# A change to a kernel

A Trainium2 kernel in raw Bass. Each change is traced through the code before it is run; then its result is given, and at the end why.

## The inputs

The reference program's inputs, by name, type and shape:

~~~text
x: float32 [2048, 256]
adj: float32 [2048, 2048]
L0_gnn_W_neigh: float32 [256, 256]
L0_gnn_b_neigh: float32 [256]
L0_gnn_W_self: float32 [256, 256]
L0_gnn_b_self: float32 [256]
L0_ffn_Wg: float32 [256, 8]
L0_ffn_bg: float32 [8]
L0_ffn_W1: float32 [8, 256, 1024]
L0_ffn_b1: float32 [8, 1024]
L0_ffn_W2: float32 [8, 1024, 256]
L0_ffn_b2: float32 [8, 256]
~~~

## The kernel

This version passes the check below. Parts that the changes do not touch are left out, as marked.

~~~python
from contextlib import ExitStack
import concourse.bass as bass
from concourse import mybir
F32 = mybir.dt.float32
F32R = mybir.dt.float32r
BF16 = mybir.dt.bfloat16
I32 = mybir.dt.int32
U32 = mybir.dt.uint32
ALU = mybir.AluOpType
ACT = mybir.ActivationFunctionType
AX = mybir.AxisListType
Rows = bass.IndirectOffsetOnAxis
P = 128
EPS = 1e-5
TOPK = 2
SLOT = 2 * P
NOWHERE = float(1 << 20)
def gnn_moe_kernel(nc, x, adj_t, wn_t, ws_t, b_neigh, b_self, wg, bg, w12, b1_t, b2, out):
    N, D = x.shape
    E, F = b1_t.shape[0], b1_t.shape[1] * b1_t.shape[2]
    T = N // P
    DC = D // P
    FC = F // P
    G1 = D + 2
    HALF = N // 2
    WW = DC * F + FC * D
    WCH = WW // 4
    MAIN = 2 * SLOT
    FIXED = E * (MAIN // SLOT)
    EARLY = 2
    SEEN = T - 6
    FIRST_SLOTS = [(h, e) for h in range(MAIN // SLOT) for e in range(EARLY)]
    MORE = (N + SLOT - MAIN) // P
    OVER = max(min(e * MORE, (TOPK * N + EARLY * SLOT - e * MAIN + e * (P - 1)) // P) for e in range(1, E + 1))
    TURNS = (OVER + 1) // 2
    SOON = 3
    NS = 2 * TURNS + 2
    RING = 4
    RW = D + 4
    TOKEN, DROP, FIRST = D, D + 1, D + 2
    assert T % RING == 0 and T >= 3 * RING and DC == 2 and FC % 2 == 0 and WCH == F
    CAP = N + SLOT + MAIN
    rows = nc.dram_tensor("rows", (E * CAP, RW), F32, kind="Internal").ap()
    with ExitStack() as ctx:
        def sb(name, shape, dt=F32):
            return ctx.enter_context(nc.sbuf_tensor(name, shape, dt))
        def sem(name):
            return ctx.enter_context(nc.semaphore(name))
        def sems(name, n=2):
            return [sem(f"{name}{j}") for j in range(n)]
        ident = sb("ident", [P, P])
        upper = sb("upper", [P, P], BF16)
        wa = sb("wa", [P, 2, WW // 2], F32R)
        ones = sb("ones", [P, P], BF16)
        iota_e = sb("iota_e", [P, E])
        tokens = sb("tokens", [P, T])
        row_no = sb("row_no", [P, MAIN // P])
        wg_sb = sb("wg_sb", [P, DC, E])
        bg_sb = sb("bg_sb", [P, E])
        bias_n = sb("bias_n", [P, D])
        bias_s = sb("bias_s", [P, D])
        bias = sb("bias", [P, D])
        x_sb = sb("x_sb", [P, T, D])
        self_sb = sb("self_sb", [P, T, D])
        stats = sb("stats", [P, T, 6])
        mv = sb("mv", [P, T, 2])
        ln = sb("ln", [P, 4, T])
        hn = sb("hn", [P, 2, D])
        adj_raw = sb("adj_raw", [P, 2, N])
        split = sb("split", [P, max(4 * WW, T * (G1 + D) + 4 * N)], F32R)
        zt = sb("zt", [P, 4 * D], F32R)
        x1 = sb("x1", [P, 2, D])
        xt = sb("xt", [P, D])
        zr = sb("zr", [P, RING, RW])
        ztf = sb("ztf", [P, D])
        sm = sb("sm", [P, 16])
        lg = sb("lg", [P, E])
        top = sb("top", [P, 2, 8])
        top_i = sb("top_i", [P, 2, 8], U32)
        hot = sb("hot", [P, TOPK, E])
        hot_pos = sb("hot_pos", [P, TOPK, E])
        mask = sb("mask", [P, 2, E], BF16)
# ... lines 83 to 91 left out
        more = sb("more", [P, E, MORE])
# ... lines 93 to 130 left out
        def adj_split(b, part):
            at = T * (G1 + D) + (2 * b + part) * N
            return split[:, at:at + N]
        def w_half(v, part, layer):
            if v == 0 and layer == 0:
                return wa[:, part, :]
            at = T * (G1 + D) + part * (WW // 2) if v == 0 else (2 * part + layer) * (WW // 2)
            return split[:, at:at + WW // 2]
        def w_chunk(v, part, c):
            return w_half(v, part, c // 2)[:, c % 2 * WCH:c % 2 * WCH + WCH]
        gw_raw = y_c[:].rearrange("p b j d -> p (b j d)").rearrange("p (c f) -> p c f", c=DC)
        gw_hi = h_hi[:, 0:FC // 2, :].rearrange("p a t -> p (a t)").rearrange("p (c f) -> p c f", c=DC)
        gw_lo = h_hi[:, FC // 2:FC, :].rearrange("p a t -> p (a t)").rearrange("p (c f) -> p c f", c=DC)
        both = ctx.enter_context(nc.psum_tensor("both", [P, 2, 512], F32))
        bank = [both[:, j, :] for j in range(2)] + [ctx.enter_context(nc.psum_tensor(f"bank{j}", [P, 512], F32)) for j in range(2, 8)]
        x_in = sems("x_in", 4)
        gw_in, bias_in = sem("gw_in"), sem("bias_in")
        consts = sem("consts")
        ones_ready = sem("ones_ready")
        dve_own = sem("dve_own")
        var_all, std_all = sem("var_all"), sem("std_all")
        gw_split = sem("gw_split")
        hn_ready, ht_ps, ht_hi, ht_lo = sem("hn_ready"), sem("ht_ps"), sem("ht_hi"), sem("ht_lo")
        gs_ps, g_hi_ready, g_done = sem("gs_ps"), sem("g_hi_ready"), sem("g_done")
        adj_in = sems("adj_in")
        adj_hi, adj_lo = sem("adj_hi"), sem("adj_lo")
        acc_done, acc_read = sem("acc_done"), sem("acc_read")
        var_ready, std_ready, z_ready = sem("var_ready"), sem("std_ready"), sem("z_ready")
        x1_out = sems("x1_out")
        zt_r_ps, zt_r_sb, logit_ps = sem("zt_r_ps"), sem("zt_r_sb"), sem("logit_ps")
        mask_ready, rank_ps, slot_ready = sem("mask_ready"), sem("rank_ps"), sem("slot_ready")
        route = sem("route")
        hot_used = sem("hot_used")
        tail_ready = sem("tail_ready")
        row_out = [sems(f"row_out{r}_") for r in range(RING)]
        table_own = sem("table_own")
# ... lines 167 to 178 left out
        passed = {e: sem(f"passed_{e}") for e in ("sp", "pool", "dve")}
        NQ = FC // 2
        RELUS = [2 + 6 * (q // 2) + 4 * (q % 2) for q in range(NQ)]
        CHOICE = 4
        LN2 = 8
        def chunked(ap, n):
            return ap if n == SLOT else ap.rearrange("p (c t) -> p c t", t=SLOT)[:, :, 0:n]
        def hidden_bank(s, q):
            return bank[2] if isinstance(s, int) and s == 0 and q == NQ - 1 else bank[2 + q]
        def settle(eng, name):
            eng.sem_inc(passed[name], 1)
        def turns_of(eng):
            eng.wait_ge(table_ready, 1)
            return eng.value_load(turns_i[0:1, 0:1], min_val=0, max_val=TURNS)
        def each_turn(eng, turns, turn):
            with eng.Fori(0, SOON) as k:
                with eng.If(k < turns):
                    turn(k)
            with eng.If(turns > SOON):
                with eng.Fori(SOON, TURNS) as k:
                    with eng.If(k < turns):
                        turn(k)
        with nc.Block() as block:
            @block.sync
            def _(sp):
                x_v = x.rearrange("(t p) d -> p t d", p=P)
                for j in range(4):
                    sp.dma_start(x_sb[:, 4 * j:4 * j + 4, :], x_v[:, 4 * j:4 * j + 4, :]).then_inc(x_in[j], 16)
                sp.dma_start(gw_raw[:, :, 0:D], wn_t.rearrange("(c p) f -> p c f", p=P)).then_inc(gw_in, 16)
                sp.dma_start(gw_raw[:, :, D:2 * D], ws_t.rearrange("(c p) f -> p c f", p=P)).then_inc(gw_in, 16)
                sp.dma_start(bias_n[:], b_neigh[None, :].to_broadcast([P, D])).then_inc(bias_in, 16)
                sp.dma_start(bias_s[:], b_self[None, :].to_broadcast([P, D])).then_inc(bias_in, 16)
                sp.dma_start(wg_sb[:], wg.rearrange("(c p) e -> p c e", p=P)).then_inc(bias_in, 16)
                sp.dma_start(bg_sb[:], bg[None, :].to_broadcast([P, E])).then_inc(bias_in, 16)
                for b in range(2):
                    sp.dma_start(adj_raw[:, b, :], adj_t[b]).then_inc(adj_in[b], 16)
                for c in range(4):
                    sp.dma_start(w_raw[:, c * WCH:c * WCH + WCH], w12[0][:, c * WCH:c * WCH + WCH]).then_inc(w_in[c], 16)
                for e in range(EARLY):
                    sp.dma_start(b1_sb[:, e, :], b1_t[e]).then_inc(b_in[e], 16)
                    sp.dma_start(b2_sb[:, e, :], b2[e:e + 1, :].to_broadcast([P, D])).then_inc(b_in[e], 16)
                sp.wait_ge(consts, 1)
                for e in range(EARLY):
                    sp.dma_start(rows[e * CAP:e * CAP + MAIN, :].rearrange("(j p) w -> p j w", p=P),
                                 zeros[:, None, :].to_broadcast([P, MAIN // P, RW])).then_inc(first_fill, 16)
                for b in range(2):
                    sp.wait_ge(adj_lo, 2 * b + 2)
                    sp.dma_start(adj_raw[:, b, :], adj_t[2 + b]).then_inc(adj_in[b], 16)
                def store(i, b):
                    sp.wait_ge(z_ready, i + 1)
                    sp.dma_start(out[bass.ds(i * P, P), :], x1[:, b, :]).then_inc(x1_out[b], 16)
                with sp.Fori(0, T // 2 - 2) as k:
                    for b in range(2):
                        store(2 * k + b, b)
                        sp.wait_ge(adj_lo, 4 * k + 2 * b + 6)
                        sp.dma_start(adj_raw[:, b, :], adj_t[bass.ds(2 * k + b + 4, 1)].rearrange("a p n -> (a p) n")).then_inc(adj_in[b], 16)
                def load_rows(b, at, n=SLOT):
                    sp.dma_start(zg[:, b, 0:n // P, :], rows[bass.ds(at, n), :].rearrange("(j p) w -> p j w", p=P)).then_inc(row_in[b], 16)
                def fill_after(e):
                    at = sp.value_load(fill_at[0:1, e:e + 1], min_val=0, max_val=E * CAP - MAIN)
                    sp.dma_start(rows[bass.ds(at, MAIN), :].rearrange("(j p) w -> p j w", p=P),
                                 zeros[:, None, :].to_broadcast([P, MAIN // P, RW])).then_inc(fill_out, 16)
                def load_weights(c, v, e):
                    hold(w_lo_ready, 4 * v - 3 + c)
                    cols = slice(c * WCH, c * WCH + WCH)
                    sp.dma_start(w_raw[:, cols], w12[bass.ds(e, 1)].rearrange("a p n -> (a p) n")[:, cols]).then_inc(w_in[c], 16)
                def load_biases(v, e):
                    sp.dma_start(b1_sb[:, v, :], b1_t[bass.ds(e, 1)].rearrange("a p n -> (a p) n")).then_inc(b_in[v], 16)
                    sp.dma_start(b2_sb[:, v, :], b2[bass.ds(e, 1), :].to_broadcast([P, D])).then_inc(b_in[v], 16)
                def first_row(u):
                    return sp.value_load(tab[0:1, 1, bass.ds(u, 1)], min_val=0, max_val=E * CAP - SLOT)
                def expert(u):
                    return sp.value_load(tab[0:1, 0, bass.ds(u, 1)], min_val=0, max_val=E - 1)
                def hold(s, value):
                    sp.wait_ge(s, value)
                    settle(sp, "sp")
                def rows_free(s):
                    hold(zt_ps, s + 1)
                    hold(kept_ready, s + 1)
                    hold(coef_step, 3 * s + 3)
                def main_rows(s):
                    h, e = FIRST_SLOTS[s] if s < len(FIRST_SLOTS) else (s % 2, s // 2)
                    load_rows(s % 2, e * CAP + h * SLOT)
# ... lines 262 to 352 left out
            def _(pool):
# ... lines 354 to 373 left out
                pool.iota(row_no[:], [[P, MAIN // P]], base=0, channel_multiplier=1, allow_small_or_imprecise_dtypes=True)
                pool.iota(tokens[:], [[P, T]], base=0, channel_multiplier=1, allow_small_or_imprecise_dtypes=True).then_inc(consts, 1)
                pool.wait_ge(consts, 1)
                pool.affine_select(ident[:], ident[:], [[-1, P]], ALU.not_equal, 1.0, base=0, channel_multiplier=1)
# ... lines 378 to 381 left out
                def scatter(i, r, k):
                    pool.wait_ge(tail_ready, i + 1)
                    pool.wait_ge(slot_ready, i + 1)
                    settle(pool, "pool")
                    for c in range(TOPK):
                        pool.indirect_dma_start(rows, Rows(slot_i[:, r, c:c + 1], 0), zr[:, r, :],
                                                None).then_inc(row_out[r][c], 16)
# ... lines 389 to 393 left out
                def keep(b, n, limit):
                    m = limit.shape[-1]
                    pool.wait_ge(row_in[b], 16 * n)
                    pool.tensor_tensor(kept[:, b, None, 0:m], zg[:, b, None, 0:m, TOKEN].bitcast(I32), limit,
                                       ALU.add).then_inc(kept_ready, 1)
                def add(s, b, n, limit, m=2):
                    for j in range(2):
                        pool.wait_ge(y_added[j], 16 * (s if j < m else FIXED))
                    keep(1 - b, n, limit)
                    pool.wait_ge(kept_ready, s + 1)
                    pool.wait_ge(y_ready, 2 * s + 2)
                    settle(pool, "pool")
                    for j in range(m):
                        pool.indirect_dma_start(out, Rows(kept[:, b, j:j + 1], 0), y_c[:, b, j, :], None,
                                                bounds_check=N - 1, oob_is_err=False,
                                                compute_op=ALU.add).then_inc(y_added[j], 16)
                pool.wait_ge(past_ready, 1)
                keep(0, 1, past[:, 0:1, :])
                for s in range(FIXED):
                    if s == FIXED - 1:
                        turns = turns_of(pool)
                    add(s, s % 2, (s + 1) // 2 + 1, past[:, s + 1:s + 2, :] if s < FIXED - 1 else past_u[:, 0:1, :])
                def turn(k):
                    for b in range(2):
                        u = 2 * k + b
                        add(u + FIXED, b, k + b + FIXED // 2 + 1, past_u[:, bass.ds(u + 1, 1), :], 1)
                each_turn(pool, turns, turn)
            @block.scalar
            def _(act):
                act.wait_ge(ones_ready, 1)
                act.activation(warm[:, 0:1], ones[:, 0:1], ACT.Sqrt)
                act.wait_ge(gw_in, 32)
                act.activation(gw_hi[:], gw_raw[:], ACT.Copy).then_inc(gw_split, 1)
                act.wait_ge(var_all, 1)
                act.activation(ln[:, 1, :], ln[:, 0, :], ACT.Sqrt).then_inc(std_all, 1)
                def rows_high(i, b):
                    act.wait_ge(ht_ps, i + 1)
                    act.activation(zt[:, 2 * D * b:2 * D * b + D], bank[b][:, 0:D], ACT.Copy).then_inc(ht_hi, 1)
                def features_high(i, b):
                    act.wait_ge(gs_ps, i + 1)
                    act.activation(g_hi[:, bass.ds(i, 1), 0:D], bank[2 + b][:, None, 0:D], ACT.Copy).then_inc(g_hi_ready, 1)
                def high(i, b, half, k):
                    act.wait_ge(adj_in[b], 16 * k + 16)
                    cols = slice(half * HALF, half * HALF + HALF)
                    act.activation(adj_split(b, 0)[:, cols], adj_raw[:, b, cols], ACT.Copy).then_inc(adj_hi, 1)
                rows_high(0, 0)
                with act.Fori(0, T // 2 - 1) as k:
                    for b in range(2):
                        rows_high(2 * k + b + 1, 1 - b)
                        features_high(2 * k + b, b)
                rows_high(T - 1, 1)
                for half, i in enumerate((T - 2, T - 1)):
                    high(0, 0, half, 0)
                    features_high(i, i % 2)
                def root(i):
                    act.wait_ge(var_ready, i + 1)
                    act.activation(sm[:, 4:5], mv[:, 0, 1:2], ACT.Sqrt, bias=eps[:]).then_inc(std_ready, 1)
                def logits_in(i):
                    act.wait_ge(zt_r_ps, i + 1)
                    act.activation(ztf[:], bank[6][:, 0:D], ACT.Copy).then_inc(zt_r_sb, 1)
                def tail(i, r, k):
                    b = r % 2
                    act.wait_ge(mask_ready, i + 1)
                    for c in range(TOPK):
                        act.wait_ge(row_out[r][c], 16 * k)
                    act.activation(zr[:, r, TOKEN:TOKEN + 1].bitcast(I32), tokens[:, bass.ds(i, 1)], ACT.Copy)
                    act.activation(zr[:, r, FIRST:FIRST + 1], top_i[:, b, 0:1], ACT.Copy)
                    act.activation(zr[:, r, DROP:DROP + 1], top[:, b, 0:1], ACT.Identity, scale=-1.0,
                                   bias=top[:, b, 1:2]).then_inc(tail_ready, 1)
                for half in range(2):
                    high(1, 1, half, 0)
                for i in range(2):
# ... lines 466 to 470 left out
                    root(i)
                def turn(i, r, k, tailed=True):
                    act.wait_ge(acc_done, i + 1)
                    high(i + 2, r % 2, 0, 2 * k + r // 2 + 1)
                    logits_in(i - 1)
                    high(i + 2, r % 2, 1, 2 * k + r // 2 + 1)
                    root(i)
                    if tailed:
                        tail(i - 2, (r + 2) % RING, k if r >= 2 else k - 1)
# ... lines 480 to 486 left out
                def high_w(v, c, n):
                    act.wait_ge(w_in[c], 16 * n)
                    act.activation(w_chunk(v, 0, c), w_raw[:, c * WCH:c * WCH + WCH], ACT.Copy).then_inc(w_hi_ready, 1)
                def high_z(s, n):
                    act.wait_ge(zt_ps, s + 1)
                    act.activation(chunked(zt[:, 0:2 * D], n), chunked(bank[6][:], n), ACT.Copy).then_inc(zt_hi_ready, 1)
                def drop(s, b, rows_n, n):
                    act.wait_ge(row_in[b], 16 * rows_n)
                    if not isinstance(s, int) or s >= 1:
                        act.wait_ge(coef_step, 3 * s)
                    act.activation(ex[:, 0:n // P], zg[:, b, 0:n // P, DROP], ACT.Exp).then_inc(ex_ready, 1)
                def relu(s, q, v, n):
                    act.wait_ge(hid_ps, NQ * s + q + 1)
                    if not isinstance(s, int) or s > 0 or q >= 2:
                        act.wait_ge(hid_lo, NQ * s + q - 1)
                    for c in range(2):
                        source = hidden_bank(s, q)[:, c * SLOT:c * SLOT + n]
                        bias = b1_sb[:, v, 2 * q + c:2 * q + c + 1]
                        act.activation(h_raw[:, q % 2, c * SLOT:c * SLOT + n], source, ACT.Relu, bias=bias).then_inc(hid_relu, 1)
                        if q % 2:
                            act.activation(h_hi[:, 2 * q + c, 0:n], source, ACT.Relu, bias=bias).then_inc(hid_relu, 1)
                def slot(s, b, v, rows_n, biases_n, chunks, weights_n, n=SLOT):
                    drop(s, b, rows_n, n)
# ... lines 510 to 523 left out
                def results(s, b, m):
                    act.wait_ge(y_biased, s + 1)
                    act.wait_ge(coef_step, 3 * s + 3)
                    if not isinstance(s, int) or s >= 2:
                        act.wait_ge(y_added[0], 16 * s - 16)
                        act.wait_ge(y_added[1], 16 * s - 16 if m == 2 else 16 * FIXED)
                    for j in range(m):
                        act.activation(y_c[:, b, j, :], y_b[:, j * D:j * D + D], ACT.Copy,
                                       scale=coef[:, b, j:j + 1]).then_inc(y_ready, 2 // m)
                def pair(k):
                    for v in range(2):
                        for h in range(2):
                            slot(4 * k + 2 * v + h, h, v, 2 * k + v + 1, k + 1, (2 * h, 2 * h + 1), 2 * k + v + 2)
# ... lines 537 to 568 left out
                    pair(k)
                results(FIXED - 1, 1, 2)
                turns = turns_of(act)
                def turn(k):
                    for b in range(2):
                        slot(2 * k + b + FIXED, b, b, k + FIXED // 2 + 1, k + E // 2 + 1, (0, 1, 2, 3), 2 * k + b + E + 2, P)
                    results(2 * k + FIXED + 1, 1, 1)
                each_turn(act, turns, turn)
            @block.vector
            def _(dve):
                own = [0]
                def link(ins):
                    own[0] += 1
                    ins.then_inc(dve_own, 1)
                    dve.wait_ge(dve_own, own[0])
                for j in range(4):
                    dve.wait_ge(x_in[j], 16)
                    for t in range(4 * j, 4 * j + 4):
                        last = dve.bn_stats(stats[:, t, :], x_sb[:, t, :])
                    if j > 0:
                        for t in range(4 * j - 4, 4 * j):
                            dve.bn_aggr(mv[:, t, :], stats[:, t, :])
                    link(last)
                for t in range(T - 4, T):
                    last = dve.bn_aggr(mv[:, t, :], stats[:, t, :])
                link(last)
                dve.tensor_scalar(ln[:, 0, :], mv[:, :, 1], EPS, None, ALU.add).then_inc(var_all, 1)
                dve.wait_ge(std_all, 1)
                link(dve.reciprocal(ln[:, 1, :], ln[:, 1, :]))
                link(dve.tensor_tensor(ln[:, 2, :], ln[:, 0, :], ln[:, 1, :], ALU.mult))
                link(dve.tensor_tensor(ln[:, 2, :], ln[:, 2, :], ln[:, 1, :], ALU.mult))
                link(dve.tensor_scalar(ln[:, 2, :], ln[:, 2, :], -0.5, 1.5, ALU.mult, ALU.add))
                link(dve.tensor_tensor(ln[:, 3, :], ln[:, 1, :], ln[:, 2, :], ALU.mult))
                def normed(i, b):
                    dve.tensor_scalar(hn[:, b, None, :], x_sb[:, bass.ds(i, 1), :], mv[:, bass.ds(i, 1), 0], ln[:, 3, bass.ds(i, 1)],
                                      ALU.subtract, ALU.mult).then_inc(hn_ready, 1)
                normed(0, 0)
                normed(1, 1)
                dve.wait_ge(gw_split, 1)
                dve.tensor_tensor(gw_lo[:], gw_raw[:], gw_hi[:], ALU.subtract).then_inc(gw_split, 1)
                dve.wait_ge(bias_in, 64)
                link(dve.tensor_tensor(bias[:], bias_n[:], bias_s[:], ALU.add))
                def rows_low(i, b, more=True):
                    dve.wait_ge(ht_hi, i + 1)
                    dve.tensor_tensor(zt[:, 2 * D * b + D:2 * D * b + 2 * D], bank[b][:, 0:D], zt[:, 2 * D * b:2 * D * b + D],
                                      ALU.subtract).then_inc(ht_lo, 1)
                    if more:
                        normed(i + 2, b)
                def features(i, b):
                    dve.wait_ge(g_hi_ready, i + 1)
                    dve.tensor_tensor(g_lo[:, bass.ds(i, 1), :], bank[2 + b][:, None, 0:D], g_hi[:, bass.ds(i, 1), 0:D],
                                      ALU.subtract)
                    dve.tensor_tensor(self_sb[:, bass.ds(i, 1), :], bank[2 + b][:, None, D:2 * D], bias[:, None, :],
                                      ALU.add).then_inc(g_done, 1)
                def low(i, b, half, k):
                    dve.wait_ge(adj_hi, 2 * i + half + 1)
                    cols = slice(half * HALF, half * HALF + HALF)
                    dve.tensor_tensor(adj_split(b, 1)[:, cols], adj_raw[:, b, cols], adj_split(b, 0)[:, cols],
                                      ALU.subtract).then_inc(adj_lo, 1)
                rows_low(0, 0)
                with dve.Fori(0, T // 2 - 2) as k:
                    for b in range(2):
                        rows_low(2 * k + b + 1, 1 - b)
                        features(2 * k + b, b)
                for i in range(T - 4, T):
                    if i + 1 < T:
                        rows_low(i + 1, (i + 1) % 2, more=i + 3 < T)
                    features(i, i % 2)
                    if i == T - 2:
                        low(0, 0, 0, 0)
                first = own[0]
                low(0, 0, 1, 0)
                for half in range(2):
                    low(1, 1, half, 0)
                dve.wait_ge(g_done, T)
                dve.wait_ge(consts, 2)
                def pick(i, b, step):
                    if step > 0:
                        dve.wait_ge(route, CHOICE * i + step)
                    if step == 0:
                        dve.wait_ge(logit_ps, i + 1)
                        dve.tensor_tensor(lg[:], bank[7][:, 0:E], bg_sb[:], ALU.add).then_inc(route, 1)
                    if step == 1:
                        if not isinstance(i, int) or i >= 2:
                            dve.wait_ge(tail_ready, i - 1)
                        settle(dve, "dve")
# ... lines 655 to 658 left out
                    if step == 3:
                        dve.tensor_tensor(hot[:], iota_e[:, None, :].to_broadcast([P, TOPK, E]),
                                          top_i[:, b, 0:TOPK, None].to_broadcast([P, TOPK, E]), ALU.is_equal).then_inc(route, 1)
                    if step == 4:
                        dve.tensor_tensor(mask[:, b, :], hot[:, 0, :], hot[:, 1, :], ALU.add).then_inc(mask_ready, 1)
                tn = [0]
                def tlink(ins):
                    tn[0] += 1
                    ins.then_inc(table_own, 1)
                    dve.wait_ge(table_own, tn[0])
                def place(i, r, k, step):
                    if step == 0:
                        dve.wait_ge(rank_ps, i + 1)
                        if isinstance(i, int) and i == SEEN - 1:
                            tlink(dve.tensor_copy(seen[:], bank[5][:, E:E + EARLY]))
                            tlink(dve.tensor_scalar(soon[:], seen[:], float(SLOT), None, ALU.min))
                            dve.tensor_scalar(gap[0:1, 0:EARLY], soon[0:1, :], -1.0, float(SLOT), ALU.mult, ALU.add).then_inc(gap_ready, 1)
                        dve.tensor_tensor(hot_pos[:], hot[:], bank[5][:, None, 0:E].to_broadcast([P, TOPK, E]),
                                          ALU.mult).then_inc(hot_used, 1)
                    if step == 1:
                        if not isinstance(i, int) or i >= RING:
# ... lines 680 to 682 left out
                        with nc.allow_low_precision(reason="row numbers, exact in float32 and as integers"):
                            dve.tensor_reduce(slot_i[:, r, :], hot_pos[:], AX.X, ALU.add).then_inc(slot_ready, 1)
                def turn(i, r, k4, choose=True, placed=True, lows=True):
                    b, k = r % 2, 2 * k4 + r // 2
                    def after(n, plain=False):
                        dve.wait_ge(dve_own, LN2 * i + first + n)
                        if plain:
                            settle(dve, "dve")
                    def placing(step):
                        place(i - 3, (r + 1) % RING, k4 if r == 3 else k4 - 1, step)
                    dve.wait_ge(acc_done, i + 1)
                    dve.tensor_scalar(sm[:, 0:1], bank[b][:, D:D + 1], EPS, None, ALU.add).then_inc(dve_own, 1)
                    if placed:
                        placing(0)
                    after(1)
                    dve.reciprocal(sm[:, 1:2], sm[:, 0:1]).then_inc(dve_own, 1)
                    if choose:
                        pick(i - 2, b, 0)
                    after(2)
                    dve.scalar_tensor_tensor(out=xt[:, None, :], in0=bank[b][:, None, 0:D], scalar=sm[:, 1:2],
                                             in1=self_sb[:, bass.ds(i, 1), :], op0=ALU.mult, op1=ALU.add).then_inc(acc_read, 1)
                    if placed:
                        placing(1)
# ... lines 706 to 709 left out
                    dve.scalar_tensor_tensor(out=x1[:, b, None, :], in0=xt[:, None, :], scalar=0.0, in1=x_sb[:, bass.ds(i, 1), :],
                                             op0=ALU.max, op1=ALU.add).then_inc(dve_own, 1)
                    if choose:
                        pick(i - 2, b, 2)
# ... lines 714 to 717 left out
                    after(3)
                    dve.bn_stats(stats[:, 0, :], x1[:, b, :]).then_inc(dve_own, 1)
                    if choose:
                        pick(i - 2, b, 3)
                    after(4, plain=True)
                    dve.bn_aggr(mv[:, 0, :], stats[:, 0, :]).then_inc(var_ready, 1)
                    if choose:
                        pick(i - 2, b, 4)
# ... lines 726 to 729 left out
                    dve.wait_ge(std_ready, i + 1)
                    dve.reciprocal(sm[:, 5:6], sm[:, 4:5]).then_inc(dve_own, 1)
                    after(5)
                    dve.scalar_tensor_tensor(out=sm[:, 6:7], in0=sm[:, 5:6], scalar=-0.5, in1=sm[:, 5:6],
                                             op0=ALU.mult, op1=ALU.mult).then_inc(dve_own, 1)
                    after(6)
                    dve.scalar_tensor_tensor(out=sm[:, 7:8], in0=mv[:, 0, 1:2], scalar=EPS, in1=sm[:, 6:7],
                                             op0=ALU.add, op1=ALU.mult).then_inc(dve_own, 1)
                    after(7)
                    dve.scalar_tensor_tensor(out=sm[:, 8:9], in0=sm[:, 7:8], scalar=1.5, in1=sm[:, 5:6],
                                             op0=ALU.add, op1=ALU.mult).then_inc(dve_own, 1)
                    after(8)
                    if not isinstance(i, int) or i >= RING:
                        for c in range(TOPK):
                            dve.wait_ge(row_out[r][c], 16 * k4)
                    dve.tensor_scalar(zr[:, r, 0:D], x1[:, b, :], mv[:, 0, 0:1], sm[:, 8:9], ALU.subtract,
                                      ALU.mult).then_inc(z_ready, 1)
                for i in range(RING):
                    turn(i, i, 0, choose=i >= 2, placed=i >= 3)
# ... lines 749 to 751 left out
                def counts():
# ... lines 753 to 762 left out
                    tlink(dve.tensor_tensor(past_f[:, 2 * EARLY:FIXED, :].rearrange("p (e h) j -> p e (h j)", h=2),
                                            row_no[:, None, :].to_broadcast([P, E - EARLY, MAIN // P]),
                                            cnt[:, EARLY:E, None].to_broadcast([P, E - EARLY, MAIN // P]), ALU.is_ge))
                    dve.tensor_scalar(past[:], past_f[:], NOWHERE, None, ALU.mult).then_inc(past_ready, 1)
                def units():
                    def over(ap):
                        return ap[:, None, :].to_broadcast([P, NS, E])
# ... lines 770 to 795 left out
                    dve.tensor_copy(tab[:, 1, :], tab_f[:, 5, :])
                    dve.tensor_scalar(past_u[:, :, 0], past_uf[:], NOWHERE, None, ALU.mult).then_inc(table_ready, 1)
                def low_w(v, c, w):
                    dve.wait_ge(w_hi_ready, 4 * w + c + 1)
                    dve.tensor_tensor(w_chunk(v, 1, c), w_raw[:, c * WCH:c * WCH + WCH], w_chunk(v, 0, c),
                                      ALU.subtract).then_inc(w_lo_ready, 1)
                def low_z(s, n):
                    dve.wait_ge(zt_hi_ready, s + 1)
                    dve.tensor_tensor(chunked(zt[:, 2 * D:4 * D], n), chunked(bank[6][:], n), chunked(zt[:, 0:2 * D], n),
                                      ALU.subtract).then_inc(zt_lo_ready, 1)
                def coefs(s, b, expert, n):
                    m = n // P
                    dve.wait_ge(ex_ready, s + 1)
                    if not isinstance(s, int) or s >= 2:
                        dve.wait_ge(y_ready, 2 * s - 2)
                    dve.scalar_tensor_tensor(out=num[:, 0:m], in0=zg[:, b, 0:m, FIRST], scalar=expert, in1=ex[:, 0:m],
                                             op0=ALU.is_equal, op1=ALU.max)
                    dve.tensor_scalar(den[:, 0:m], ex[:, 0:m], 1.0, None, ALU.add).then_inc(coef_step, 1)
                    dve.wait_ge(coef_step, 3 * s + 1)
                    dve.reciprocal(den[:, 0:m], den[:, 0:m]).then_inc(coef_step, 1)
                    dve.wait_ge(coef_step, 3 * s + 2)
                    dve.tensor_tensor(coef[:, b, 0:m], den[:, 0:m], num[:, 0:m], ALU.mult).then_inc(coef_step, 1)
                def hidden(s, q, n):
                    dve.wait_ge(hid_relu, RELUS[-1] * s + RELUS[q])
                    raw = chunked(h_raw[:, q % 2, :], n)
                    hi, lo = (chunked(h[:, 2 * q:2 * q + 2, :].rearrange("p a t -> p (a t)"), n) for h in (h_hi, h_lo))
                    if q % 2 == 0:
                        dve.tensor_copy(hi, raw).then_inc(hid_hi, 1)
                        dve.wait_ge(hid_hi, NQ // 2 * s + q // 2 + 1)
                    dve.tensor_tensor(lo, raw, hi, ALU.subtract).then_inc(hid_lo, 1)
                def biased(s, v, n):
                    m = n // P
                    dve.wait_ge(y_ps, s + 1)
                    if not isinstance(s, int) or s >= 1:
                        dve.wait_ge(y_ready, 2 * s)
                    dve.tensor_tensor(y_b[:, 0:m * D].rearrange("p (j d) -> p j d", j=m), both[:, 0:m, 0:D],
                                      b2_sb[:, v, None, :].to_broadcast([P, m, D]), ALU.add).then_inc(y_biased, 1)
                def slot(s, b, v, chunks, w, expert, n=SLOT):
                    coefs(s, b, expert, n)
# ... lines 835 to 849 left out
                def pair(k):
                    for v in range(2):
                        for h in range(2):
                            slot(4 * k + 2 * v + h, h, v, (2 * h, 2 * h + 1), 2 * k + v + 1, iota_e[:, bass.ds(2 * k + v, 1)])
# ... lines 854 to 859 left out
                def placed(i):
                    for step in range(2):
                        place(i, i % RING, i // RING, step)
                def picked(i):
                    for step in range(5):
                        pick(i, i % 2, step)
# ... lines 866 to 889 left out
                def turn(k):
                    for b in range(2):
                        slot(2 * k + b + FIXED, b, b, (0, 1, 2, 3), 2 * k + b + E + 1, tab_f[:, 0, bass.ds(2 * k + b, 1)], P)
                each_turn(dve, turns, turn)
            @block.tensor
            def _(pe):
                pe.wait_ge(consts, 2)
                def rows_t(i, b):
                    pe.wait_ge(hn_ready, i + 1)
                    if not isinstance(i, int) or i >= 2:
                        pe.wait_ge(ht_lo, i - 1)
                    for c in range(DC):
                        last = pe.transpose(bank[b][:, c * P:c * P + P], hn[:, b, c * P:c * P + P], ident[:])
                    last.then_inc(ht_ps, 1)
                def products(out_ap, terms):
                    for n, (o, w, m) in enumerate(terms):
                        last = pe.matmul(o, w, m, start=(n == 0), stop=(n == len(terms) - 1), skip_group_check=True)
                    return last
                def features(i, b):
                    pe.wait_ge(ht_lo, i + 1)
                    if not isinstance(i, int) or i >= 2:
                        pe.wait_ge(g_done, i - 1)
                    hi, lo = zt[:, 2 * D * b:2 * D * b + D], zt[:, 2 * D * b + D:2 * D * b + 2 * D]
                    terms = []
                    for c in range(DC):
                        cc = slice(c * P, c * P + P)
                        terms += [(bank[2 + b][:], hi[:, cc], gw_hi[:, c, :]), (bank[2 + b][:], hi[:, cc], gw_lo[:, c, :]),
                                  (bank[2 + b][:], lo[:, cc], gw_hi[:, c, :])]
                    products(None, terms).then_inc(gs_ps, 1)
                rows_t(0, 0)
                rows_t(1, 1)
                pe.wait_ge(gw_split, 2)
                for i in range(2):
                    features(i, i)
# ... lines 924 to 930 left out
                def aggregate(b, j0, j1):
                    hi, lo = adj_split(b, 0), adj_split(b, 1)
                    for j in range(j0, j1):
                        jj = slice(j * P, j * P + P)
                        pe.matmul(bank[b][:, 0:G1], hi[:, jj], g_hi[:, j, :], start=(j == 0), stop=False, skip_group_check=True)
                        pe.matmul(bank[b][:, 0:D], hi[:, jj], g_lo[:, j, :], start=False, stop=False, skip_group_check=True)
                        last = pe.matmul(bank[b][:, 0:G1], lo[:, jj], g_hi[:, j, :], start=False, stop=(j == T - 1),
                                         skip_group_check=True)
                    return last
                def transpose_z(i, r):
                    pe.wait_ge(z_ready, i + 1)
                    if not isinstance(i, int) or i >= 1:
                        pe.wait_ge(zt_r_sb, i)
                    for c in range(DC):
                        last = pe.transpose(bank[6][:, c * P:c * P + P], zr[:, r, c * P:c * P + P], ident[:])
                    last.then_inc(zt_r_ps, 1)
                def logits(i):
                    pe.wait_ge(zt_r_sb, i + 1)
                    if not isinstance(i, int) or i >= 1:
                        pe.wait_ge(route, CHOICE * i - CHOICE + 1)
                    for c in range(DC):
                        last = pe.matmul(bank[7][:, 0:E], ztf[:, c * P:c * P + P], wg_sb[:, c, :], start=(c == 0), stop=(c == DC - 1))
                    last.then_inc(logit_ps, 1)
                def ranks(i, b):
                    if isinstance(i, int) and i == 0:
                        pe.matmul(bank[5][:, 0:2 * E], ones[:], first_rows[:], start=True, stop=True, skip_group_check=True)
                    else:
                        pe.wait_ge(hot_used, i)
                        pe.matmul(bank[5][:, 0:E], others[:], mask[:, 1 - b, :], start=False, stop=True, skip_group_check=True)
                    if isinstance(i, int) and i == SEEN:
                        pe.wait_ge(gap_ready, 1)
                        pe.matmul(bank[5][:, 0:E], ones[:], gap[:], start=False, stop=True, skip_group_check=True)
                    pe.wait_ge(mask_ready, i + 1)
                    pe.matmul(bank[5][:, E:2 * E], ones[:], mask[:, b, :], start=False, stop=True, skip_group_check=True)
                    pe.matmul(bank[5][:, 0:E], upper[:], mask[:, b, :], start=False, stop=True,
                              skip_group_check=True).then_inc(rank_ps, 1)
                def transpose_slot(s, b, n, m=2):
                    pe.wait_ge(row_in[b], 16 * n)
                    if not isinstance(s, int) or s >= 1:
                        pe.wait_ge(zt_lo_ready, s)
                    for j in range(m):
                        for c in range(DC):
                            last = pe.transpose(bank[6][:, c * SLOT + j * P:c * SLOT + j * P + P], zg[:, b, j, c * P:c * P + P], ident[:])
                    last.then_inc(zt_ps, 1)
                def tile(i, r, back=3, first=False):
                    b = r % 2
                    pe.wait_ge(adj_lo, 2 * i + 1)
                    if back >= 2:
                        pe.wait_ge(acc_read, i - 1)
                    aggregate(b, 0, T // 4)
                    if back >= 2:
                        transpose_z(i - 2, (r + 2) % RING)
                    aggregate(b, T // 4, T // 2)
                    pe.wait_ge(adj_lo, 2 * i + 2)
                    if back >= 2:
                        logits(i - 2)
                    if first:
                        aggregate(b, T // 2, T // 2 + 2)
                        pe.wait_ge(zt_r_sb, T - 2)
                        transpose_slot(0, 0, 1)
                        aggregate(b, T // 2 + 2, T - 2)
                    else:
                        aggregate(b, T // 2, T - 2)
                    if back >= 3:
                        ranks(i - 3, 1 - b)
                    aggregate(b, T - 2, T).then_inc(acc_done, 1)
                pe.wait_ge(g_done, T)
                for i in range(RING):
                    tile(i, i, back=i)
                with pe.Fori(1, T // RING - 1) as k:
                    for r in range(RING):
                        tile(RING * k + r, r)
                for i in range(T - RING, T):
                    tile(i, i % RING, first=i == T - 1)
                def hidden(s, q, v, n):
                    z_hi, z_lo = zt[:, 0:2 * D], zt[:, 2 * D:4 * D]
                    w_hi, w_lo = w_half(v, 0, 0), w_half(v, 1, 0)
                    for c in range(2):
                        o = hidden_bank(s, q)[:, c * SLOT:c * SLOT + n]
                        terms = []
                        for d in range(DC):
                            f = slice(d * F + (2 * q + c) * P, d * F + (2 * q + c) * P + P)
                            t = slice(d * SLOT, d * SLOT + n)
                            terms += [(o, w_hi[:, f], z_hi[:, t]), (o, w_hi[:, f], z_lo[:, t]), (o, w_lo[:, f], z_hi[:, t])]
                        last = products(o, terms)
                    last.then_inc(hid_ps, 1)
                def second(s, c, v, n):
                    w_hi, w_lo = w_half(v, 0, 1), w_half(v, 1, 1)
# ... lines 1019 to 1043 left out
                for c in range(FC):
# ... lines 1045 to 1050 left out
                    last = second(0, c, 0, SLOT)
                last.then_inc(y_ps, 1)
                pe.wait_ge(hot_used, T)
                pe.matmul(bank[5][:, 0:E], others[:], mask[:, 1, :], start=False, stop=True,
                          skip_group_check=True).then_inc(rank_ps, 1)
                def slot(s, b, v, w, next_rows, n=SLOT):
                    pe.wait_ge(zt_lo_ready, s + 1)
# ... lines 1058 to 1069 left out
                    for c in range(FC):
                        last = second(s, c, v, n)
                    last.then_inc(y_ps, 1)
                def pair(k):
                    for v in range(2):
                        for h in range(2):
                            slot(4 * k + 2 * v + h, h, v, 2 * k + v, 2 * k + v + h + 1)
# ... lines 1077 to 1082 left out
                def turn(k):
                    for b in range(2):
                        slot(2 * k + b + FIXED, b, b, 2 * k + b + E, k + b + FIXED // 2 + 1, P)
                each_turn(pe, turns, turn)
def kernel(x, adj, L0_gnn_W_neigh, L0_gnn_b_neigh, L0_gnn_W_self, L0_gnn_b_self, L0_ffn_Wg, L0_ffn_bg,
# ... lines 1088 to 1110 left out
    for name, a in arrays.items():
        arrays[name] = a = np.ascontiguousarray(a)
        args[name] = nc.dram_tensor(name, a.shape, mybir.dt.from_np(a.dtype), kind="ExternalInput").ap()
    out = nc.dram_tensor("out", x.shape, F32, kind="ExternalOutput").ap()
# ... lines 1115 to 1117 left out
~~~

## The check

Each version is built for the chip and then run in the instruction-level simulator with its race detector on. The run must end, and the outputs must be finite and agree with the reference within bounds. A version can fail by a data race, a semaphore race, a deadlock, NaN or inf, wrong values, a read of memory that it has not written, or a refusal by the build. The simulator fills memory that was never written with NaN and refuses most reads of bytes that still belong to an earlier tile.

## Change 1, to the kernel above

~~~diff
--- before.py
+++ after.py
@@ -64,7 +64,7 @@
         self_sb = sb("self_sb", [P, T, D])
         stats = sb("stats", [P, T, 6])
         mv = sb("mv", [P, T, 2])
-        ln = sb("ln", [P, 4, T])
+        ln = sb("ln", [P, 6, T])
         hn = sb("hn", [P, 2, D])
         adj_raw = sb("adj_raw", [P, 2, N])
         split = sb("split", [P, max(4 * WW, T * (G1 + D) + 4 * N)], F32R)
@@ -144,11 +144,11 @@
         both = ctx.enter_context(nc.psum_tensor("both", [P, 2, 512], F32))
         bank = [both[:, j, :] for j in range(2)] + [ctx.enter_context(nc.psum_tensor(f"bank{j}", [P, 512], F32)) for j in range(2, 8)]
         x_in = sems("x_in", 4)
-        gw_in, bias_in = sem("gw_in"), sem("bias_in")
+        gw_in, bias_in, gate_in = sem("gw_in"), sem("bias_in"), sem("gate_in")
         consts = sem("consts")
         ones_ready = sem("ones_ready")
         dve_own = sem("dve_own")
-        var_all, std_all = sem("var_all"), sem("std_all")
+        var_all, std_all, ln_ready = sem("var_all"), sem("std_all"), sem("ln_ready")
         gw_split = sem("gw_split")
         hn_ready, ht_ps, ht_hi, ht_lo = sem("hn_ready"), sem("ht_ps"), sem("ht_hi"), sem("ht_lo")
         gs_ps, g_hi_ready, g_done = sem("gs_ps"), sem("g_hi_ready"), sem("g_done")
@@ -202,14 +202,17 @@
             @block.sync
             def _(sp):
                 x_v = x.rearrange("(t p) d -> p t d", p=P)
-                for j in range(4):
+                def load_x(j):
                     sp.dma_start(x_sb[:, 4 * j:4 * j + 4, :], x_v[:, 4 * j:4 * j + 4, :]).then_inc(x_in[j], 16)
+                load_x(0)
                 sp.dma_start(gw_raw[:, :, 0:D], wn_t.rearrange("(c p) f -> p c f", p=P)).then_inc(gw_in, 16)
                 sp.dma_start(gw_raw[:, :, D:2 * D], ws_t.rearrange("(c p) f -> p c f", p=P)).then_inc(gw_in, 16)
                 sp.dma_start(bias_n[:], b_neigh[None, :].to_broadcast([P, D])).then_inc(bias_in, 16)
                 sp.dma_start(bias_s[:], b_self[None, :].to_broadcast([P, D])).then_inc(bias_in, 16)
-                sp.dma_start(wg_sb[:], wg.rearrange("(c p) e -> p c e", p=P)).then_inc(bias_in, 16)
-                sp.dma_start(bg_sb[:], bg[None, :].to_broadcast([P, E])).then_inc(bias_in, 16)
+                for j in range(1, 4):
+                    load_x(j)
+                sp.dma_start(wg_sb[:], wg.rearrange("(c p) e -> p c e", p=P)).then_inc(gate_in, 16)
+                sp.dma_start(bg_sb[:], bg[None, :].to_broadcast([P, E])).then_inc(gate_in, 16)
                 for b in range(2):
                     sp.dma_start(adj_raw[:, b, :], adj_t[b]).then_inc(adj_in[b], 16)
                 for c in range(4):
@@ -422,10 +425,17 @@
             def _(act):
                 act.wait_ge(ones_ready, 1)
                 act.activation(warm[:, 0:1], ones[:, 0:1], ACT.Sqrt)
+                def root_of(j):
+                    act.wait_ge(var_all, j + 1)
+                    act.activation(ln[:, 1, 4 * j:4 * j + 4], ln[:, 0, 4 * j:4 * j + 4], ACT.Sqrt).then_inc(std_all, 1)
+                def normed(i):
+                    if i % 4 == 0:
+                        act.wait_ge(ln_ready, i // 4 + 1)
+                    act.activation(hn[:, i % 2, None, :], x_sb[:, i:i + 1, :], ACT.Identity, scale=ln[:, 4, i:i + 1],
+                                   bias=ln[:, 5, i:i + 1]).then_inc(hn_ready, 1)
+                root_of(0)
                 act.wait_ge(gw_in, 32)
                 act.activation(gw_hi[:], gw_raw[:], ACT.Copy).then_inc(gw_split, 1)
-                act.wait_ge(var_all, 1)
-                act.activation(ln[:, 1, :], ln[:, 0, :], ACT.Sqrt).then_inc(std_all, 1)
                 def rows_high(i, b):
                     act.wait_ge(ht_ps, i + 1)
                     act.activation(zt[:, 2 * D * b:2 * D * b + D], bank[b][:, 0:D], ACT.Copy).then_inc(ht_hi, 1)
@@ -436,11 +446,17 @@
                     act.wait_ge(adj_in[b], 16 * k + 16)
                     cols = slice(half * HALF, half * HALF + HALF)
                     act.activation(adj_split(b, 0)[:, cols], adj_raw[:, b, cols], ACT.Copy).then_inc(adj_hi, 1)
+                normed(0)
+                normed(1)
                 rows_high(0, 0)
-                with act.Fori(0, T // 2 - 1) as k:
-                    for b in range(2):
-                        rows_high(2 * k + b + 1, 1 - b)
-                        features_high(2 * k + b, b)
+                normed(2)
+                for i in range(T - 2):
+                    rows_high(i + 1, 1 - i % 2)
+                    if i + 3 < T:
+                        normed(i + 3)
+                    features_high(i, i % 2)
+                    if i in (0, 4, 8):
+                        root_of(i // 4 + 1)
                 rows_high(T - 1, 1)
                 for half, i in enumerate((T - 2, T - 1)):
                     high(0, 0, half, 0)
@@ -581,39 +597,30 @@
                     own[0] += 1
                     ins.then_inc(dve_own, 1)
                     dve.wait_ge(dve_own, own[0])
-                for j in range(4):
-                    dve.wait_ge(x_in[j], 16)
-                    for t in range(4 * j, 4 * j + 4):
-                        last = dve.bn_stats(stats[:, t, :], x_sb[:, t, :])
-                    if j > 0:
-                        for t in range(4 * j - 4, 4 * j):
-                            dve.bn_aggr(mv[:, t, :], stats[:, t, :])
-                    link(last)
-                for t in range(T - 4, T):
+                def moments(t):
+                    if t % 4 == 0:
+                        dve.wait_ge(x_in[t // 4], 16)
+                    link(dve.bn_stats(stats[:, t, :], x_sb[:, t, :]))
                     last = dve.bn_aggr(mv[:, t, :], stats[:, t, :])
-                link(last)
-                dve.tensor_scalar(ln[:, 0, :], mv[:, :, 1], EPS, None, ALU.add).then_inc(var_all, 1)
-                dve.wait_ge(std_all, 1)
-                link(dve.reciprocal(ln[:, 1, :], ln[:, 1, :]))
-                link(dve.tensor_tensor(ln[:, 2, :], ln[:, 0, :], ln[:, 1, :], ALU.mult))
-                link(dve.tensor_tensor(ln[:, 2, :], ln[:, 2, :], ln[:, 1, :], ALU.mult))
-                link(dve.tensor_scalar(ln[:, 2, :], ln[:, 2, :], -0.5, 1.5, ALU.mult, ALU.add))
-                link(dve.tensor_tensor(ln[:, 3, :], ln[:, 1, :], ln[:, 2, :], ALU.mult))
-                def normed(i, b):
-                    dve.tensor_scalar(hn[:, b, None, :], x_sb[:, bass.ds(i, 1), :], mv[:, bass.ds(i, 1), 0], ln[:, 3, bass.ds(i, 1)],
-                                      ALU.subtract, ALU.mult).then_inc(hn_ready, 1)
-                normed(0, 0)
-                normed(1, 1)
-                dve.wait_ge(gw_split, 1)
-                dve.tensor_tensor(gw_lo[:], gw_raw[:], gw_hi[:], ALU.subtract).then_inc(gw_split, 1)
-                dve.wait_ge(bias_in, 64)
-                link(dve.tensor_tensor(bias[:], bias_n[:], bias_s[:], ALU.add))
-                def rows_low(i, b, more=True):
+                    if t % 4 == 3:
+                        link(last)
+                        q = slice(t - 3, t + 1)
+                        dve.tensor_scalar(ln[:, 0, q], mv[:, q, 1], EPS, None, ALU.add).then_inc(var_all, 1)
+                def norms(j):
+                    q = slice(4 * j, 4 * j + 4)
+                    dve.wait_ge(std_all, j + 1)
+                    link(dve.reciprocal(ln[:, 1, q], ln[:, 1, q]))
+                    link(dve.scalar_tensor_tensor(out=ln[:, 2, q], in0=ln[:, 1, q], scalar=-0.5, in1=ln[:, 1, q],
+                                                  op0=ALU.mult, op1=ALU.mult))
+                    link(dve.tensor_tensor(ln[:, 3, q], ln[:, 2, q], ln[:, 0, q], ALU.mult))
+                    link(dve.scalar_tensor_tensor(out=ln[:, 4, q], in0=ln[:, 3, q], scalar=1.5, in1=ln[:, 1, q],
+                                                  op0=ALU.add, op1=ALU.mult))
+                    dve.scalar_tensor_tensor(out=ln[:, 5, q], in0=mv[:, q, 0], scalar=-1.0, in1=ln[:, 4, q],
+                                             op0=ALU.mult, op1=ALU.mult).then_inc(ln_ready, 1)
+                def rows_low(i, b):
                     dve.wait_ge(ht_hi, i + 1)
                     dve.tensor_tensor(zt[:, 2 * D * b + D:2 * D * b + 2 * D], bank[b][:, 0:D], zt[:, 2 * D * b:2 * D * b + D],
                                       ALU.subtract).then_inc(ht_lo, 1)
-                    if more:
-                        normed(i + 2, b)
                 def features(i, b):
                     dve.wait_ge(g_hi_ready, i + 1)
                     dve.tensor_tensor(g_lo[:, bass.ds(i, 1), :], bank[2 + b][:, None, 0:D], g_hi[:, bass.ds(i, 1), 0:D],
@@ -625,17 +632,31 @@
                     cols = slice(half * HALF, half * HALF + HALF)
                     dve.tensor_tensor(adj_split(b, 1)[:, cols], adj_raw[:, b, cols], adj_split(b, 0)[:, cols],
                                       ALU.subtract).then_inc(adj_lo, 1)
+                for t in range(4):
+                    moments(t)
+                norms(0)
+                dve.wait_ge(gw_split, 1)
+                dve.tensor_tensor(gw_lo[:], gw_raw[:], gw_hi[:], ALU.subtract).then_inc(gw_split, 1)
                 rows_low(0, 0)
-                with dve.Fori(0, T // 2 - 2) as k:
-                    for b in range(2):
-                        rows_low(2 * k + b + 1, 1 - b)
-                        features(2 * k + b, b)
-                for i in range(T - 4, T):
-                    if i + 1 < T:
-                        rows_low(i + 1, (i + 1) % 2, more=i + 3 < T)
+                rows_low(1, 1)
+                dve.wait_ge(bias_in, 32)
+                link(dve.tensor_tensor(bias[:], bias_n[:], bias_s[:], ALU.add))
+                moments(4)
+                moments(5)
+                for i in range(T):
+                    if i in (1, 5, 9):
+                        norms(i // 4 + 1)
                     features(i, i % 2)
+                    if i + 2 < T:
+                        rows_low(i + 2, i % 2)
+                    if i == 0:
+                        moments(6)
+                        moments(7)
+                    elif i <= T // 2:
+                        moments(i + T // 2 - 1)
                     if i == T - 2:
                         low(0, 0, 0, 0)
+                dve.wait_ge(gate_in, 32)
                 first = own[0]
                 low(0, 0, 1, 0)
                 for half in range(2):
@@ -995,6 +1016,7 @@
                         ranks(i - 3, 1 - b)
                     aggregate(b, T - 2, T).then_inc(acc_done, 1)
                 pe.wait_ge(g_done, T)
+                pe.wait_ge(gate_in, 32)
                 for i in range(RING):
                     tile(i, i, back=i)
                 with pe.Fori(1, T // RING - 1) as k:
~~~

### Trace

1. The hunks, in order. T = 16, since four loads of four tiles fill `x_sb[:, T, D]`.
 - `ln` grows from 4 to 6 rows of T.
 - Semaphores `gate_in` and `ln_ready` are new.
 - SP: `load_x(0)` goes first, then gw and the biases, then `load_x(1..3)`. `wg_sb` and `bg_sb` now count on `gate_in`.
 - ACT: `root_of(j)` takes the root of four columns of `ln`; `normed(i)` writes `hn[:, i % 2]` from `ln` rows 4 and 5.
 - ACT: the rows/features loop is unrolled, with `normed(i + 3)` inside and `root_of` at i = 0, 4, 8.
 - DVE: `moments(t)` and `norms(j)` replace the whole-T statistics, and `normed` leaves DVE.
 - DVE: the loop is reordered to `norms`, `features(i)`, `rows_low(i + 2)`, `moments`. `gate_in` is waited on before `first`.
 - PE: a wait on `gate_in` stands before the tiles.

2. Size and operands. `ln` grows by 2 * 16 * 4 = 128 bytes per partition, which is small. `scale=ln[:, 4, i:i + 1]` and `bias=ln[:, 5, i:i + 1]` are [P, 1] fp32 operands in SBUF. The ScalarE page of the Trainium skill allows per-partition pointer operands for both. The new DVE instructions take fp32 SBUF operands with matching [P, 4] shapes.

3. Loads and their waits. `moments(t)` waits on `x_in[t // 4]` at t % 4 == 0, and each `x_in[j]` still gets one increment of 16. `bias_in` now gets 32 from its two DMAs, and `dve.wait_ge(bias_in, 32)` matches the full total. `gate_in` reaches 32 from two DMAs, and both consumers wait for the full 32. `wg_sb` (PE) and `bg_sb` (DVE) are covered by those two waits. `gw_in` is unchanged at 32. This closes.

4. The statistics chain for group 0. `link(dve.bn_stats(...))` completes before `bn_aggr` of the same t. At t = 3, `link(last)` waits for the aggregate, then `ln[:, 0, 0:4]` is written and var_all = 1.
 ACT `root_of(0)` waits for var_all >= 1, writes `ln[:, 1, 0:4]`, and std_all = 1. DVE `norms(0)` waits for std_all >= 1. Its read of `ln[:, 0, q]` is ordered through that same round trip.
 Rows 1, 2, 3 and 4 are linked one after another. Row 5 increments `ln_ready` after row 4 has been waited for. `normed(0)` waits for ln_ready >= 1, and by that chain it also follows the x load.
 Value check: row 2 is -0.5 r², row 3 is -0.5 r² v, and row 4 is (1.5 - 0.5 r² v) r. Row 5 is -mean * row 4. ACT then forms x * rstd - mean * rstd, which is the layer norm.

5. Can ACT overwrite `hn` while PE still reads it? `normed(2)` writes slot 0 after `rows_high(0, 0)`, which waited for ht_ps >= 1, so transpose 0 has finished. In the loop, `normed(i + 3)` follows `rows_high(i + 1)`, which waits for ht_ps >= i + 2. The slot (i + 3) % 2 was last read by transpose i + 1. At i = 5 that is `normed(8)` after ht_ps >= 7, slot 0, reader transpose 6. The reuse is ordered.

6. First pass through the interleaved loops, ACT side. The order is `root_of(0)`, `gw_hi`, `normed(0)`, `normed(1)`, `rows_high(0)` (ht_hi = 1), `normed(2)`. Iteration i = 0 then gives `rows_high(1)` (ht_hi = 2), `normed(3)`, `features_high(0)` (g_hi_ready = 1). Next comes `if i in (0, 4, 8): root_of(i // 4 + 1)`, so `root_of(1)` executes `act.wait_ge(var_all, 2)`. Only iteration i = 1, after this wait, issues `rows_high(2)`, the third increment of `ht_hi`.

7. First pass, DVE side. The order is `moments(0..3)` (var_all = 1), `norms(0)`, `gw_lo`, `rows_low(0)` needing ht_hi >= 1, `rows_low(1)` needing ht_hi >= 2, `bias`, `moments(4)`, `moments(5)`. Iteration i = 0 then gives `features(0)` needing g_hi_ready >= 1, which ACT supplies. Next is `rows_low(i + 2, i % 2)`, which is `rows_low(2, 0)` and executes `dve.wait_ge(ht_hi, 3)`. Only after it come `moments(6)` and `moments(7)`. The second increment of `var_all` is at t = 7, under `if t % 4 == 3`.

8. Does any other instruction supply either count? `ht_hi` is incremented only in `rows_high`, once per i, so it stands at 2 until `rows_high(2)`. `var_all` is incremented only at t = 3, 7, 11, 15, so it stands at 1 until `moments(7)`.
 ACT waits in `root_of(1)` for DVE's `moments(7)`. That sits behind `rows_low(2)` on DVE, which waits for ACT's `rows_high(2)`, and that sits behind `root_of(1)` on ACT. Each wait sits in its engine's in-order stream, so neither engine can pass it. The circle closes on every schedule, whatever PE does in its partly left-out feature loop.

9. Could PE or a DMA break the circle? PE's `features(0)` needs ht_lo >= 1 and gw_split >= 2, and both are given before the block. A later transpose 2 needs hn_ready >= 3 and ht_lo >= 1, also given. So PE can raise ht_ps to 3, but ACT is not waiting there. No DMA increments `var_all` or `ht_hi`. Nothing breaks it.

10. The middle and late roots, for completeness. At ACT i = 4, `root_of(2)` wants var_all >= 3, from `moments(11)`. DVE reaches that at i = 4 (4 + 8 - 1 = 11), behind `rows_low(6)`, which wants ht_hi >= 7. `rows_high(6)` is at ACT i = 5, again behind the root. At i = 8, `root_of(3)` wants `moments(15)`, which is behind `rows_low(10)`, while `rows_high(10)` is at ACT i = 9. The same circle would form at each root.

11. Remaining places. `first = own[0]` is taken after every new link, and all those loops are Python loops, so the LN2 counts of `after(n)` stay aligned. `features(i)` still writes `g_lo` and `self_sb` before `g_done`. `rows_low(i + 2)` writes the low half of `zt` after waiting for ht_hi of that tile. None of these produces an earlier fault before the stall.

12. Weighing. The accesses executed before the stall are ordered by the chains in steps 3 to 5. The ring between `act.wait_ge(var_all, 2)` and `dve.wait_ge(ht_hi, 3)` is certain and is met in the first loop iteration. The forecast is a deadlock between ACT and DVE, with PE, Pool and SP held up behind them.

Verdict before the run: it deadlocks (chance of passing: 2 in 100).

### Result

The version deadlocked.

~~~text
DeadlockException: Deadlock detected!
simulate(): machine quiescent with 29 timeline(s) still parked — deadlock:
  core 0 I-1246: parked on SemWait { wait: SyncWait { sync_type: semaphore, id: 140, ant_name: Some("tail_ready"), wait_mode: sem_ge_reg, wait_value: None, wait_reg: Some("Pool_tmp_1242") }, receive_overhead_ns: 8 }
  core 0 I-1676: parked on SemWait { wait: SyncWait { sync_type: semaphore, id: 110, ant_name: Some("var_all"), wait_mode: sem_ge_imm, wait_value: Some(2), wait_reg: None }, receive_overhead_ns: 8 }
  core 0 I-2785: parked on SemWait { wait: SyncWait { sync_type: semaphore, id: 116, ant_name: Some("ht_hi"), wait_mode: sem_ge_imm, wait_value: Some(3), wait_reg: None }, receive_overhead_ns: 7 }
[cut]
~~~

## Trying a fix

Steps 6 to 8 already found this ring: ACT is parked on `var_all` >= 2 and DVE on `ht_hi` >= 3. A repair must let DVE reach `moments(7)` before `rows_low(2)`. Moving the moments ahead cures all three roots and leaves each root issued before its `norms`.

~~~diff
--- before.py
+++ after.py
@@ -648,6 +648,4 @@
                         norms(i // 4 + 1)
                     features(i, i % 2)
-                    if i + 2 < T:
-                        rows_low(i + 2, i % 2)
                     if i == 0:
                         moments(6)
@@ -655,4 +653,6 @@
                     elif i <= T // 2:
                         moments(i + T // 2 - 1)
+                    if i + 2 < T:
+                        rows_low(i + 2, i % 2)
                     if i == T - 2:
                         low(0, 0, 0, 0)
~~~

After `features(0)`, `features(4)` and `features(8)`, whose g_hi ACT supplies before each root, DVE now reaches t = 7, 11 and 15 without a further `ht_hi`. ACT then issues `rows_high(2)` before `normed(4)` waits on `ln_ready`, so `norms(1)` is reachable too. No count or buffer changes. The remaining risk is the left-out PE feature loop and anything the early stall hid; a pass is likely. Chance of passing: 90 in 100.

The patched version passed the check.

The pass confirms that the ring is gone at all three roots. The patched version was not run on a chip. The patch cures the fault by issue order alone and adds no wait. At i = 0 to 8 `rows_low(i + 2, i % 2)` now queues behind `moments`. The try said that a repair must let DVE reach `moments(7)` before `rows_low(2)`, which is too strict: ACT could instead issue `rows_high(2)` before `root_of(1)`, with `normed(4)` after both, and the later roots likewise. The split by groups stays whole.

## Why change 1 failed

The deciding rule comes from the code: each of the two counts has a single producer, and that producer is queued behind its own engine's wait for the other count. The PSUM page of the Trainium skill calls the ScalarE and VectorE queues strict FIFO, so a chip would be expected to hang too (not run).

Before the change, DVE finished all the statistics and ACT took the one root before either engine entered the rows and features loop. No wait for statistics stood inside that loop.

The trace in hindsight. The forecast was right, and by the real cause. Step 8 decided it, from the positions set out in steps 6 and 7, and they hold. Step 9's remark that PE can raise `ht_ps` to 3 leans on the partly left-out PE loop, but the cycle does not depend on it, since each of the two counts is raised by ACT or DVE alone. Step 10's later circles, at i = 4 and i = 8, were never reached in the failing run; the patched version opens those as well, because the moved `moments` call serves every i up to 8. The orderings found sound in steps 3 to 5 fit the patched version, which keeps those lines.

To carry over. When whole-array work is split into groups interleaved across two in-order engines, write each engine's waits and increments in order for the first trip and for each later trip that holds a wait between groups. Check that no increment one engine awaits sits, on the other engine, behind a wait for something the first engine issues only after its own wait.
